# A change to a kernel

A Trainium2 kernel in raw Bass for eight cores. Each change is traced through the code before it is run; then its result is given, and at the end why.

## The inputs

From the reference program:

~~~python
kernel_name = 'mk_seq_postln_d1_jaxref_1024_a810b8'
def setup_inputs(seed: int = 0):
    np.random.seed(seed)
    _w = jnp.asarray
    def _L0_attn_setup():
        import jax, jax.numpy as jnp
        import numpy as np
        D_MODEL = 1024
        NUM_HEADS = 16
        B, S = (1, 4096)
        key = jax.random.key(seed)
        kx, kq, kk, kv, ko = jax.random.split(key, 5)
        std = (1.0 / D_MODEL) ** 0.5
        def trunc(k):
            return std * jax.random.truncated_normal(k, -3.0, 3.0, (D_MODEL, D_MODEL), dtype=jnp.float32)
        return {'x': jax.random.normal(kx, (B, S, D_MODEL), dtype=jnp.float32), 'W_Q': trunc(kq), 'W_K': trunc(kk), 'W_V': trunc(kv), 'W_O': trunc(ko)}
    _L0_attn_in = _L0_attn_setup()
    def _L0_ffn_setup():
        import jax, jax.numpy as jnp
        import numpy as np
        DIM = 1024
        HID = 2816
        E = 8
        TOP_K = 2
        EPS = 1e-06
        def _rmsnorm(x, w):
            var = jnp.mean(jnp.square(x), axis=-1, keepdims=True)
            return x * jax.lax.rsqrt(var + EPS) * w
        key = jax.random.key(seed)
        ks = jax.random.split(key, 5)
        x = jax.random.normal(ks[0], (4, 2048, DIM), dtype=jnp.float32)
        norm_weight = jnp.ones((DIM,), dtype=jnp.float32)
        router_weight = jax.random.normal(ks[1], (E, DIM), dtype=jnp.float32) * 0.02
        gate_up_weight = jax.random.normal(ks[2], (E, 2 * HID, DIM), dtype=jnp.float32) * (0.02 / np.sqrt(E))
        down_weight = jax.random.normal(ks[3], (E, DIM, HID), dtype=jnp.float32) * (0.02 / np.sqrt(E))
        residual_alpha = jnp.float32(1.0)
        return {'x': x, 'norm_weight': norm_weight, 'router_weight': router_weight, 'gate_up_weight': gate_up_weight, 'down_weight': down_weight, 'residual_alpha': residual_alpha}
    _L0_ffn_in = _L0_ffn_setup()
    _d = {
        "L0_attn_x": _L0_attn_in["x"],
        "L0_attn_W_Q": _L0_attn_in["W_Q"],
        "L0_attn_W_K": _L0_attn_in["W_K"],
        "L0_attn_W_V": _L0_attn_in["W_V"],
        "L0_attn_W_O": _L0_attn_in["W_O"],
        "L0_ffn_norm_weight": _L0_ffn_in["norm_weight"],
        "L0_ffn_router_weight": _L0_ffn_in["router_weight"],
        "L0_ffn_gate_up_weight": _L0_ffn_in["gate_up_weight"],
        "L0_ffn_down_weight": _L0_ffn_in["down_weight"],
        "L0_ffn_residual_alpha": _L0_ffn_in["residual_alpha"],
    }
    _x0 = _d["L0_attn_x"]
    _d["L0_attn_x"] = jax.random.normal(jax.random.fold_in(jax.random.key(seed), 1), (4, 4096, 1024), dtype=_x0.dtype)
    del _x0
    return _d
~~~

## The kernel

This version passes the check below. Parts that the changes do not touch are left out, as marked.

~~~python
import numpy as np
import concourse.bass as bass
import concourse.mybir as mybir
from concourse.bass_utils import run_bass_kernel_spmd
F32 = mybir.dt.float32
BF16 = mybir.dt.bfloat16
I32 = mybir.dt.int32
AF = mybir.ActivationFunctionType
ALU = mybir.AluOpType
AX = mybir.AxisListType
D = 1024
S = 4096
B = 4
HID = 2816
E = 8
TOK = 2048
HC = HID // 128
NT = TOK // 128
def steps_of(s):
    full = [[(c, 0, 512, 0)] for c in range(8 * s + 1)] + [[(8 * s + 4, 0, 512, 0)]]
    return full + [[(8 * s + 1, 128, 384, 0)], [(8 * s + 5, 128, 384, 0)],
                   [(8 * s + 2, 256, 256, 0), (8 * s + 6, 256, 256, 256)],
                   [(8 * s + 3, 384, 128, 0), (8 * s + 7, 384, 128, 128)]]
STEPS = [(s, k, p) for s in range(4) for k, p in enumerate(steps_of(s))]
NST = len(STEPS)
S0 = [sum(len(steps_of(x)) for x in range(s)) for s in range(5)]
NPAIR = 8
SHIFT = 36.0
LAST_ROW = {False: ("R", 7), True: ("R", 11)}
UNITS_AT = {
    (0, 4): [("K", 0)],
    (1, 4): [("K", 1)], (1, 6): [("K", 2)], (1, 8): [("K", 3)], (1, 10): [("K", 4)], (1, 12): [("K", 5)],
    (2, 4): [("K", 6)], (2, 5): [("R", 0)], (2, 6): [("K", 7)], (2, 7): [("R", 1)], (2, 8): [("Q", 0)], (2, 9): [("R", 2)],
    (2, 10): [("Q", 1)], (2, 11): [("R", 3)], (2, 12): [("Q", 2)], (2, 13): [("R", 4)], (2, 14): [("Q", 3)], (2, 15): [("R", 5)],
    (2, 16): [("V", 0)], (2, 17): [("R", 6)], (2, 18): [("R", 7)], (2, 19): [("V", 1)], (2, 21): [("V", 2)],
    (3, 4): [("R", 8)], (3, 5): [("V", 3)], (3, 6): [("R", 9)], (3, 8): [("R", 10)], (3, 9): [("V", 4)], (3, 10): [("R", 11)],
    (3, 13): [("V", 5)], (3, 14): [("B", 0)], (3, 17): [("V", 6)], (3, 21): [("V", 7)],
}
LN_STEPS = {1: (7, 9, 11, 13), 2: (8, 12, 16, 20), 3: (8, 12, 16, 20)}
WO_STEPS = {1: (4, 5, 6, 7, 8, 9, 10, 11), 2: (4, 6, 8, 10, 12, 14, 16, 18), 3: (4, 6, 8, 10, 12, 14, 16, 18)}
TR_STEPS = {5: 0, 7: 1, 9: 2, 11: 3, 13: 4, 15: 5, 17: 6, 19: 7}
LG_STEPS = {9: 0, 13: 1, 17: 2, 20: 3}
TAIL = [("W", 0, 24), ("T", 0, 16), ("W", 0, 25), ("T", 0, 17), ("W", 0, 26), ("W", 0, 27), ("L", 0, 8), ("T", 0, 18), ("N", 0, 12),
        ("T", 0, 19), ("W", 0, 28), ("W", 0, 29), ("L", 0, 9), ("T", 0, 20), ("N", 0, 13), ("T", 0, 21), ("W", 0, 30), ("W", 0, 31),
        ("L", 0, 10), ("T", 0, 22), ("N", 0, 14), ("T", 0, 23), ("T", 0, 24), ("L", 0, 11), ("T", 0, 25), ("N", 0, 15)] + [
            ("T", 0, 26), ("L", 0, 12), ("T", 0, 27), ("T", 0, 28), ("L", 0, 13), ("T", 0, 29), ("T", 0, 30), ("L", 0, 14), ("T", 0, 31), ("L", 0, 15)]
def units_at(j, s, k):
    if j < NPAIR - 1:
        return [(u, j + 1, 8 * (j % 2) + i if u == "V" else i) for u, i in UNITS_AT.get((s, k), [])
                if u != "V" or j < NPAIR - 2]
    out = []
    if s > 0 and k in WO_STEPS[s]:
        out.append(("W", 0, 8 * (s - 1) + WO_STEPS[s].index(k)))
    if s > 1 and k in TR_STEPS:
        out.append(("T", 0, 8 * (s - 2) + TR_STEPS[k]))
    if s > 1 and k in LG_STEPS:
        out.append(("L", 0, 4 * (s - 2) + LG_STEPS[k]))
    return out
def first_units():
    out = []
    for hw in range(8):
        out.append(("K", 0, hw))
        if hw % 2 == 0:
            out.append(("Q", 0, hw // 2))
        out += [("V", 0, 2 * hw), ("V", 0, 2 * hw + 1), ("R", 0, hw)]
        if hw % 2 == 0:
            out.append(("R", 0, 8 + hw // 2))
    return out + [("B", 0, 0)]
UNO = {}
UEND = []
for u_ in first_units():
    UNO[u_] = len(UNO)
NFIRST = len(UNO)
for j_ in range(NPAIR):
    for s_, k_, _ in STEPS:
        for u_ in units_at(j_, s_, k_):
            UNO[u_] = len(UNO)
        if k_ == S0[s_ + 1] - S0[s_] - 1:
            UEND.append(len(UNO))
for u_ in TAIL:
    if u_[0] != "N":
        UNO[u_] = len(UNO)
NUNIT = len(UNO)
ROWS = [u for u in UNO if u[0] == "R"]
ROWNO = {u: i for i, u in enumerate(ROWS)}
def token_index(half):
    return np.concatenate([np.arange(128) + 128 * (8 * w + 2 * i + half) for w in range(4) for i in range(4)])
NBIG, NSML = 8, 7
TILES = [(512 * i, 512) for i in range(NBIG)] + [(512 * NBIG + 256 * i, 256) for i in range(NSML)]
SLOTS = 512 * NBIG + 256 * NSML
ROWS0 = [sum(n // 128 for _, n in TILES[:i]) for i in range(len(TILES) + 1)]
RG = 18
RW = 28
NEV = 3
TURN_AT = [6, 10, 14, 18]
STG = [hc for hc in range(HC) if hc % 11 not in (1, 3, 5, 7, 9)]
NSTG = len(STG)
C_IOTA, C_TIE, C_THR, C_HC, C_LOW, C_ID2 = 0, 8, 16, 32, 54, 118
NCST = 120
def build_nc():
    nc = bass.Bass("TRN2", target_bir_lowering=False)
    xw = nc.dram_tensor("xw", [8 * 128, 8 * 512], F32, kind="ExternalInput").ap()
    xo = nc.dram_tensor("xo", [TOK, D], F32, kind="ExternalInput").ap()
    wqk = nc.dram_tensor("wqk", [8 * 128, 2 * D], F32, kind="ExternalInput").ap()
    wv = nc.dram_tensor("wv", [4 * 128, 8 * 256], F32, kind="ExternalInput").ap()
    wo = nc.dram_tensor("wo", [128, 8 * D], F32, kind="ExternalInput").ap()
    am = nc.dram_tensor("am", [128, 256], F32, kind="ExternalInput").ap()
    rtt = nc.dram_tensor("rtt", [128, 8 * E], F32, kind="ExternalInput").ap()
    nwt = nc.dram_tensor("nwt", [128, 8], F32, kind="ExternalInput").ap()
    idn = nc.dram_tensor("idn", [128, 128], F32, kind="ExternalInput").ap()
    blk = nc.dram_tensor("blk", [128, 2], F32, kind="ExternalInput").ap()
    nwb = nc.dram_tensor("nwb", [128, D], F32, kind="ExternalInput").ap()
    alb = nc.dram_tensor("alb", [128, 1], F32, kind="ExternalInput").ap()
    wgu = nc.dram_tensor("wgu", [E * HID, 2 * D], F32, kind="ExternalInput").ap()
    wdn = nc.dram_tensor("wdn", [E * HID, D], F32, kind="ExternalInput").ap()
    cst = nc.dram_tensor("cst", [128, NCST], F32, kind="ExternalInput").ap()
    tri = nc.dram_tensor("tri", [128, 256], F32, kind="ExternalInput").ap()
    xres = nc.dram_tensor("xres", [TOK, D], F32, kind="Internal").ap()
    xs = nc.dram_tensor("xs", [SLOTS, D], BF16, kind="Internal").ap()
    wgub = nc.dram_tensor("wgub", [E * NSTG * 128, 2 * D], BF16, kind="Internal").ap()
    wdnb = nc.dram_tensor("wdnb", [E * NSTG * 128, D], BF16, kind="Internal").ap()
    ys = nc.dram_tensor("ys", [SLOTS, D], F32, kind="Internal").ap()
    out = nc.dram_tensor("out", [TOK, D], F32, kind="ExternalOutput").ap()
    cur = [(nc.sbuf_base + 63) // 64 * 64]
    def place(name, shape, dt):
        off = (cur[0] + 63) // 64 * 64
        cur[0] = off + int(np.prod(shape[1:])) * (2 if dt == BF16 else 4)
        assert cur[0] <= nc.sbuf_top, name
        return nc.alloc_sbuf_tensor_at(name, shape, dt, offset=off).ap()
    def place_at(name, shape, dt, off):
        assert off + int(np.prod(shape[1:])) * (2 if dt == BF16 else 4) <= nc.sbuf_top, name
        return nc.alloc_sbuf_tensor_at(name, shape, dt, offset=off).ap()
    smalls = place("smalls", [128, 8], F32)
    stat = place("stat", [128, 10 * NT], F32)
    lgs = place("lgs", [128, NT * E], F32)
    cs = place("cs", [128, NCST], F32)
    trib = place("trib", [128, 256], BF16)
    alsb = place("alsb", [128, 1], F32)
    mbf = place("mbf", [128, NT * E], BF16)
    rs = [place(f"rs{i}", [128, 64], F32) for i in range(12)]
    pos1 = place("pos1", [128, NT], I32)
    pos2 = place("pos2", [128, NT], I32)
    widx = place("widx", [128, 15 * HC], I32)
    idb = place("idb", [128, 128], BF16)
    widxs = place("widxs", [128, 15 * NSTG], I32)
    zt = place("zt", [128, 256], BF16)
    cw1 = place("cw1", [128, NT], F32)
    cw2 = place("cw2", [128, NT], F32)
    amb = place("amb", [128, 256], BF16)
    blkb = place("blkb", [128, 2], BF16)
    ones2 = place("ones2", [2, 128], F32)
    wrt = place("wrt", [128, 8 * E], F32)
    nwtb = place("nwtb", [128, 8], F32)
    kqm = place("kqm", [2, 16], F32)
    bnd = [place(f"bnd{i}", [128, 4], F32) for i in range(2)]
    oY = (cur[0] + 63) // 64 * 64
    xsb = place("xsb", [128, 8 * 4096], BF16)
    y_sb = place("y_sb", [128, 8 * TOK], BF16)
    oK = (cur[0] + 63) // 64 * 64
    kT, qT, vv = [], [], []
    for i in range(2):
        kT.append(place(f"kT{i}", [128, S], BF16))
        qT.append(place(f"qT{i}", [128, TOK], BF16))
        vv.append(place(f"vv{i}", [128, 32 * 384], BF16))
    pt = [place(f"pt{i}", [128, 1024], BF16) for i in range(3)]
    oW = (cur[0] + 63) // 64 * 64
    wqkb = [place(f"wqkb{i}", [128, 2 * D], BF16) for i in range(2)]
    wvb = [place(f"wvb{i}", [128, 8 * 256], BF16) for i in range(2)]
    sq = [place(f"sq{i}", [128, 512], BF16) for i in range(2)]
    oL = (cur[0] + 63) // 64 * 64
    lnS = place("lnS", [128, 512], F32)
    rden = place("rden", [128, 512], F32)
    endA = cur[0]
    cur[0] = oY
    wob = place("wob", [128, 8 * D], BF16)
    xh = [place(f"xh{i}", [128, D], F32) for i in range(8)]
    xot = [place(f"xot{i}", [128, D], F32) for i in range(2)]
    nwsb = place("nwsb", [128, D], F32)
    ident = place("ident", [128, 128], F32)
    assert cur[0] <= oY + 8 * 4096 * 2
    ntok = place_at("ntok", [128, NT * D], BF16, oK)
    rw = [place_at(f"rw{i}", [128, NT * E], F32, oL + 512 * i) for i in range(8)]
    xhT = [place_at(f"xhT{i}", [128, D], F32, oW + 4096 * i) for i in range(2)]
    sqd1 = place_at("sqd1", [128, D], BF16, oW + 16384)
    cur[0] = oY
    xt = [place(f"xt{i}", [128, 8 * 512], BF16) for i in range(2)]
    hid = place("hid", [128, HC * 512], BF16)
    oG = (cur[0] + 63) // 64 * 64
    gu = [place(f"gu{i}", [128, 2 * D], BF16) for i in range(RG)]
# ... lines 190 to 200 left out
    sc = [nc.alloc_psum_tensor(f"sc{i}", [128, 1024], F32).ap() for i in range(2)]
    pa = [nc.alloc_psum_tensor(f"pa{i}", [128, 1024], F32).ap() for i in range(2)]
    pb = [t[:, h * 512:(h + 1) * 512] for t in sc + pa for h in range(2)]
    turned = pb[7].bitcast(BF16)
    def vones(buf, c, hh):
        o = c * 384 + hh // 2 * 192 + hh % 2 * 64
        return vv[buf][:, o:o + 128]
    def sem(name):
        return nc.alloc_semaphore(name=name)
# ... lines 210 to 215 left out
    l_rt = sem("l_rt")
    l_wot = sem("l_wot")
    l_nw = sem("l_nw")
    l_al = sem("l_al")
# ... lines 220 to 235 left out
    l_out = [sem(f"l_out{i}") for i in range(2)]
    p_u1 = sem("p_u1")
    p_qk = sem("p_qk")
    p_pv = sem("p_pv")
    p_rank = sem("p_rank")
    p_tr = sem("p_tr")
# ... lines 242 to 280 left out
    NQK = NPAIR * NST
    ST = [stat[:, i * NT:(i + 1) * NT] for i in range(10)]
    sA, sB, nmean, ssq, lnv, rstd, msq, lnm, r2s = ST[:9]
    def col(a, tt):
        return a[:, tt:tt + 1]
    def masked_no(n):
        j, i = n // NST, n % NST
        s, k, _ = STEPS[i]
        d = max(0, k - 8 * s + 1)
        return 32 * j + 8 * s + (0, 1, 2, 3, 4, 6, 8)[d]
    def unit_bank(slot, u):
        return pb[4 + 2 * ((slot + 1) % 2) + u % 2]
    def tensor_program(e):
        def unit(slot, key):
            kind, j, i = key
            u = UNO[key]
            o = unit_bank(slot, u)
            if u >= 2:
# ... lines 299 to 301 left out
            if kind == "K" or kind == "Q":
                hw = i if kind == "K" else 2 * i
                c0 = D if kind == "K" else 0
                e.wait_ge(l_wqk[j % 2], 16 * (j // 2 + 1))
                e.wait_ge(l_x[hw], 16)
# ... lines 307 to 309 left out
            elif kind == "V":
                g = j // 2 if j == 0 else (j + 1) // 2
                e.wait_ge(l_wv[g % 2], 16 * (g // 2 + 1))
                e.wait_ge(l_x[i // 2], 16)
# ... lines 314 to 335 left out
            elif kind == "L":
                e.wait_ge(v_u1, UNO[("T", 0, 2 * i + 1)] + 1)
                for dc in range(8):
                    m = e.matmul(o[:, 0:E], xhT[i % 2][:, dc * 128:(dc + 1) * 128], wrt[:, dc * E:(dc + 1) * E],
                                 start=(dc == 0), stop=(dc == 7))
            else:
                tt, half = i // 2, i % 2
                if i == 0:
                    e.wait_ge(l_wot, 16)
                if i % 8 == 0:
                    e.wait_ge(v_y, 2 * (4 * 7 + tt // 4 + 1))
                for ic in range(8):
                    m = e.matmul(o[:, :], y_sb[:, ic * TOK + tt * 128:ic * TOK + (tt + 1) * 128],
                                 wob[:, ic * D + half * 512:ic * D + half * 512 + 512], start=(ic == 0), stop=(ic == 7))
            m.then_inc(p_u1, 1)
        def scores(n):
            j, i = n // NST, n % NST
            s, k, parts = STEPS[i]
            if n >= 2:
                e.wait_ge(a_exp, n - 1)
            if i == 0:
                e.wait_ge(v_u1, max(UNO[("K", j, 7)], UNO[("Q", j, 3)]) + 1)
            for x, (c, q0, w, c0) in enumerate(parts):
                for hh in range(2):
# ... lines 360 to 363 left out
        def values(n):
            j, i = n // NST, n % NST
            s, k, parts = STEPS[i]
            slot = 4 * j + s
# ... lines 368 to 370 left out
            if k == 0:
                e.wait_ge(v_u1, UEND[slot - 1] if slot > 0 else NFIRST)
                if slot >= 2:
                    e.wait_ge(v_y, 2 * (slot - 1))
            last = i + 1 == S0[s + 1]
            for x, (c, q0, w, c0) in enumerate(parts):
                for hh in range(2):
                    m = e.matmul(pa[slot % 2][:, hh * 512 + q0:hh * 512 + 512], vones(j // 2 % 2, c, 2 * (j % 2) + hh),
                                 pt[n % 3][:, hh * 512 + c0:hh * 512 + c0 + w], start=(k == 0 and x == 0),
                                 stop=(last and x == len(parts) - 1))
            m.then_inc(p_pv, 1)
        e.wait_ge(v_const, 1)
        for key in first_units():
            unit(-1, key)
        scores(0)
        for n in range(NQK):
            j, i = n // NST, n % NST
            s, k, _ = STEPS[i]
            if n + 1 < NQK:
                scores(n + 1)
            for key in units_at(j, s, k):
                unit(4 * j + s, key)
            if n > 0:
                values(n - 1)
        values(NQK - 1)
        e.wait_ge(a_exp, NQK)
        for key in TAIL:
            if key[0] != "N":
# ... lines 399 to 403 left out
        def turn(r):
            e.wait_ge(l_row[r % 4], 16 * (r // 4 + 1))
            if r > 0:
                e.wait_ge(v_xt, r)
            for dc in range(8):
                m = e.transpose(turned[:, dc * 128:(dc + 1) * 128], xrow[r % 4][:, dc * 128:(dc + 1) * 128], idb[:, :])
            m.then_inc(p_tr, 1)
# ... lines 411 to 414 left out
        dn = 0
        for i, (base, n) in enumerate(TILES):
            x = xt[i % 2]
            e.wait_ge(v_xt, ROWS0[i + 1])
            for hc in range(HC):
                g = HC * i + hc
                e.wait_ge(l_gu[g % RG], 16 * (g // RG + 1))
                if g >= 2:
# ... lines 423 to 432 left out
                m.then_inc(p_u, 1)
                if i + 1 < len(TILES) and hc in TURN_AT[0:TILES[i + 1][1] // 128]:
                    turn(ROWS0[i + 1] + TURN_AT.index(hc))
            for tq in range(n // 128):
                for half in range(2):
                    if dn >= 3:
                        e.wait_ge(v_ev, dn - 2)
                    for hc in range(HC):
                        w = HC * i + hc
                        if tq == 0 and half == 0:
                            e.wait_ge(l_wd[w % RW], 16 * (w // RW + 1))
                            e.wait_ge(v_hid, w + 1)
                        m = e.matmul(pb[4 + dn % 3][:, :], hid[:, hc * 512 + tq * 128:hc * 512 + (tq + 1) * 128],
                                     wd[w % RW][:, half * 512:half * 512 + 512], start=(hc == 0), stop=(hc == HC - 1))
                    m.then_inc(p_d, 1)
                    dn += 1
    def scalar_program(e):
        def bound(j):
            b = bnd[j % 2]
            e.wait_ge(v_bm, j + 1)
            e.activation(b[:, 1:2], b[:, 0:1], AF.Ln, bias=smalls[:, 2:3]).then_inc(a_bl, 1)
            e.wait_ge(a_bl, j + 1)
            e.activation(b[:, 2:3], b[:, 1:2], AF.Exp, scale=0.5).then_inc(a_bd, 1)
        def denominator(slot):
            e.wait_ge(p_pv, slot // 4 * NST + S0[slot % 4 + 1])
            if slot >= 1:
                e.wait_ge(a_rl, slot)
            e.activation(lnS[0:64, :], pa[slot % 2][64:128, 0:512], AF.Ln).then_inc(a_lnl, 1)
            e.activation(lnS[64:128, :], pa[slot % 2][0:64, 512:1024], AF.Ln).then_inc(a_lnl, 1)
            e.wait_ge(a_lnl, 2 * slot + 2)
            if slot >= 1:
                e.wait_ge(v_y, 2 * slot)
            e.activation(rden[:, :], lnS[:, :], AF.Exp, scale=-1.0).then_inc(a_rl, 1)
# ... lines 466 to 478 left out
        bound(0)
        for n in range(NQK):
            j, i = n // NST, n % NST
            s, k, parts = STEPS[i]
            w = sum(p[2] for p in parts)
            e.wait_ge(p_qk, n + 1)
            if n >= 3:
                e.wait_ge(p_pv, n - 2)
            if i == 0:
                e.wait_ge(v_bound, j + 1)
            e.activation(pt[n % 3].rearrange("p (h q) -> p h q", h=2)[:, :, 0:w],
                         sc[n % 2].rearrange("p (h q) -> p h q", h=2)[:, :, 0:w], AF.Exp, scale=0.125,
                         bias=bnd[j % 2][:, 3:4]).then_inc(a_exp, 1)
            if k == 1 and n > 1:
                denominator(4 * j + s - 1)
            if (s, k) == (3, 17) and j < NPAIR - 1:
                bound(j + 1)
            if j == NPAIR - 1 and s > 0 and k in LN_STEPS[s]:
                moments(4 * (s - 1) + LN_STEPS[s].index(k))
        denominator(4 * NPAIR - 1)
        for tt in range(12, 16):
            moments(tt)
        n = 2 * NT
        e.wait_ge(v_lg, 1)
        e.activation(rw[1][:, :], rw[0][:, :], AF.Exp).then_inc(a_ue, 1)
        for i, (base, nn) in enumerate(TILES):
            for hc in range(HC):
                g = HC * i + hc
                e.wait_ge(p_g, g + 1)
                if g >= 2:
# ... lines 509 to 527 left out
    def vector_program(e):
        steps = [0]
        def step(op):
            steps[0] += 1
            op.then_inc(v_step, 1)
            e.wait_ge(v_step, steps[0])
# ... lines 534 to 542 left out
        def unit(slot, key):
            kind, j, i = key
            u = UNO[key]
            o = unit_bank(slot, u)
            e.wait_ge(p_u1, u + 1)
            if kind == "K":
                if j >= 2:
                    e.wait_ge(p_qk, (j - 1) * NST)
                e.tensor_copy(kT[j % 2][:, i * 512:(i + 1) * 512], o[:, :]).then_inc(v_u1, 1)
            elif kind == "Q":
                if j >= 2:
                    e.wait_ge(p_qk, (j - 1) * NST)
                e.tensor_copy(qT[j % 2][:, i * 512:(i + 1) * 512], o[:, :]).then_inc(v_u1, 1)
            elif kind == "V":
                g = j // 2 if j == 0 else (j + 1) // 2
                if g >= 2:
                    e.wait_ge(p_pv, 2 * (g - 1) * NST)
                e.tensor_copy(vv[g % 2][:, 2 * i * 384:(2 * i + 2) * 384].rearrange("p (c a w) -> p c a w", c=4, a=3)[:, :, 0:3:2, :],
                              o.rearrange("p (c a w) -> p c a w", c=4, a=2)).then_inc(v_u1, 1)
            elif kind == "R":
                if i == 0 and j > 0:
                    e.wait_ge(p_u1, UNO[("B", j - 1, 0)] + 1)
                e.tensor_reduce(kqm[:, i:i + 1], o[0:2, :], axis=AX.X, op=ALU.max).then_inc(v_u1, 1)
                if (kind, i) == LAST_ROW[j > 0]:
# ... lines 567 to 571 left out
            elif kind == "B":
                if j >= 2:
                    e.wait_ge(a_exp, (j - 1) * NST)
                e.tensor_reduce(bnd[j % 2][:, 0:1], o[:, 0:2], axis=AX.X, op=ALU.max).then_inc(v_u1, 1)
                e.engine_nop().then_inc(v_bm, 1)
            elif kind == "T":
                tt, half = i // 2, i % 2
                if tt >= 2:
                    e.wait_ge(p_u1, UNO[("L", 0, tt - 2)] + 1)
                e.tensor_copy(xhT[tt % 2][:, half * 512:half * 512 + 512], o[:, :]).then_inc(v_u1, 1)
            elif kind == "L":
                e.wait_ge(a_rstd, 2 * i + 2)
                e.tensor_scalar(lgs[:, i * E:(i + 1) * E], o[:, 0:E], col(r2s, i), None, ALU.mult).then_inc(v_u1, 1)
            else:
                tt, half = i // 2, i % 2
                if half == 0:
                    e.wait_ge(l_xo[tt % 2], 16 * (tt // 2 + 1))
                    if tt >= 8:
                        e.wait_ge(l_xres, 16 * (tt - 7))
                        e.wait_ge(p_u1, UNO[("T", 0, 2 * (tt - 8) + 1)] + 1)
                e.scalar_tensor_tensor(xh[tt % 8][:, half * 512:half * 512 + 512], o[:, :], 1.0,
                                       xot[tt % 2][:, half * 512:half * 512 + 512], ALU.mult, ALU.add,
                                       accum_out=col(sA if half == 0 else sB, tt)).then_inc(v_u1, 1)
                if half == 1:
                    e.wait_ge(v_u1, u + 1)
                    step(e.tensor_scalar(col(nmean, tt), col(sA, tt), col(sB, tt), -1.0 / D, ALU.add, ALU.mult))
                    e.engine_nop().then_inc(v_z1, 1)
        def minus_bound(j):
            e.wait_ge(a_bd, j + 1)
            e.tensor_scalar(bnd[j % 2][:, 3:4], bnd[j % 2][:, 2:3], -0.125, SHIFT, ALU.mult, ALU.add).then_inc(v_bound, 1)
        def weighted(slot):
            j, s = slot // 4, slot % 4
            e.wait_ge(a_rl, slot + 1)
            for hh in range(2):
                e.tensor_tensor(y_sb[hh * 64:(hh + 1) * 64, j * TOK + s * 512:j * TOK + (s + 1) * 512],
                                pa[slot % 2][hh * 64:(hh + 1) * 64, hh * 512:(hh + 1) * 512],
                                rden[hh * 64:(hh + 1) * 64, :], ALU.mult).then_inc(v_y, 1)
        def normed(tt):
            e.wait_ge(a_rstd, 2 * tt + 1)
            e.tensor_scalar(col(msq, tt), col(ssq, tt), col(rstd, tt), col(rstd, tt), ALU.mult, ALU.mult).then_inc(v_var, 1)
            e.tensor_scalar(xh[tt % 8][:, :], xh[tt % 8][:, :], col(nmean, tt), col(rstd, tt), ALU.add, ALU.mult).then_inc(v_xh, 1)
            e.wait_ge(a_rstd, 2 * tt + 2)
            e.wait_ge(v_xh, tt + 1)
            e.scalar_tensor_tensor(ntok[:, tt * D:(tt + 1) * D], xh[tt % 8][:, :], col(r2s, tt), nwsb[:, :],
                                   ALU.mult, ALU.mult).then_inc(v_ntok, 1)
# ... lines 617 to 620 left out
        e.wait_ge(l_am, 16)
        for n in range(NQK):
            j, i = n // NST, n % NST
            s, k, parts = STEPS[i]
            slot = 4 * j + s
            for x, (c, q0, w, c0) in enumerate(parts):
                if k >= 8 * s:
                    m0 = 0 if c % 8 < 4 else 128
                    e.wait_ge(a_exp, n + 1)
                    p3 = pt[n % 3].rearrange("p (h q) -> p h q", h=2)[:, :, c0:c0 + 128]
                    e.tensor_tensor(p3, p3, amb[:, m0:m0 + 128].unsqueeze(1).to_broadcast([128, 2, 128]), ALU.mult).then_inc(v_msk, 1)
            for key in units_at(j, s, k):
                unit(slot, key)
            if k == 2 and n > 2:
                weighted(slot - 1)
            if (s, k) == (3, 19) and j < NPAIR - 1:
                minus_bound(j + 1)
            if j == NPAIR - 1 and s == 0 and k == 3:
                e.wait_ge(l_nw, 16)
                e.wait_ge(l_rt, 32)
                for dc in range(8):
                    e.tensor_scalar(wrt[:, dc * E:(dc + 1) * E], wrt[:, dc * E:(dc + 1) * E], nwtb[:, dc:dc + 1], None, ALU.mult)
            if j == NPAIR - 1 and s > 0 and k in LN_STEPS[s]:
                normed(4 * (s - 1) + LN_STEPS[s].index(k))
        weighted(4 * NPAIR - 1)
        for key in TAIL:
            if key[0] == "N":
                normed(key[2])
            else:
                unit(32, key)
        e.wait_ge(v_u1, NUNIT)
        e.wait_ge(l_al, 16)
        step(e.tensor_scalar(alsb[:, :], alsb[:, :], -0.5, 2.0, ALU.max, ALU.min))
        step(e.tensor_scalar_mul(alsb[:, :], alsb[:, :], 0.5))
        def t3(a):
            return a.rearrange("p (t e) -> p t e", e=E)
        def over_e(a):
            return a.unsqueeze(2).to_broadcast([128, NT, E])
        def over_t(a):
            return a.unsqueeze(1).to_broadcast([128, NT, E])
        iota = cs[:, C_IOTA:C_IOTA + E]
        c16 = [rs[i][:, 0:NT] for i in range(8)]
# ... lines 663 to 668 left out
        step(e.scalar_tensor_tensor(t3(cand), t3(eq), -1000.0, over_t(iota), ALU.mult, ALU.add))
        step(e.tensor_reduce(c16[1], t3(cand), axis=AX.X, op=ALU.min))
        step(e.tensor_tensor(t3(mk1), t3(cand), over_e(c16[1]), ALU.is_equal))
        step(e.scalar_tensor_tensor(pp2[:, :], mk1[:, :], -2.0, u[:, :], ALU.mult, ALU.add))
        step(e.tensor_reduce(c16[2], t3(pp2), axis=AX.X, op=ALU.max))
        step(e.tensor_tensor(t3(eq), t3(pp2), over_e(c16[2]), ALU.is_equal))
        step(e.scalar_tensor_tensor(t3(cand), t3(eq), -1000.0, over_t(iota), ALU.mult, ALU.add))
        step(e.tensor_reduce(c16[3], t3(cand), axis=AX.X, op=ALU.min))
        step(e.tensor_tensor(t3(mk2), t3(cand), over_e(c16[3]), ALU.is_equal))
        e.tensor_tensor(mbf[:, :], mk1[:, :], mk2[:, :], ALU.add).then_inc(v_m, 1)
# ... lines 679 to 688 left out
        for d in (1, 2, 4, 8):
            e.tensor_copy(nxt[:, 0:d * E], cur_[:, 0:d * E])
            step(e.tensor_tensor(nxt[:, d * E:], cur_[:, d * E:], cur_[:, 0:(NT - d) * E], ALU.add))
            cur_, nxt = nxt, (sb if nxt is sa else sa)
        step(e.tensor_tensor(rank[:, :], rank[:, :], cur_[:, :], ALU.add))
        step(e.tensor_tensor(rank[:, :], rank[:, :], tot[:, :], ALU.subtract))
        cnt = cur_[:, (NT - 1) * E:NT * E]
        def s8(i):
            return rs[i][:, 0:E]
        full, rem, key, tmp, give, cf, sm, cum = [s8(i) for i in range(8)]
        lim, dif = s8(8), s8(9)
# ... lines 700 to 729 left out
        step(e.tensor_reduce(tex[:, 8:15], rw[7][:, 64:120].rearrange("p (a b) -> p a b", a=7), axis=AX.X, op=ALU.add))
        step(e.tensor_scalar(tex[:, 8:15], tex[:, 8:15], 7.0, None, ALU.min))
        step(e.scalar_tensor_tensor(widxs.rearrange("p (a b) -> p a b", a=15), tex.unsqueeze(2).to_broadcast([128, 15, NSTG]), float(NSTG * 128),
                                    cs[:, C_HC:C_HC + NSTG].unsqueeze(1).to_broadcast([128, 15, NSTG]), ALU.mult, ALU.add))
        e.scalar_tensor_tensor(widx.rearrange("p (a b) -> p a b", a=15), tex.unsqueeze(2).to_broadcast([128, 15, HC]), float(HID),
                               cs[:, C_HC:C_HC + HC].unsqueeze(1).to_broadcast([128, 15, HC]), ALU.mult, ALU.add).then_inc(v_idx, 1)
        step(e.tensor_tensor(tmp, cum, sm, ALU.subtract))
        step(e.tensor_scalar(tmp, tmp, 256.0, 512.0 * NBIG, ALU.mult, ALU.add))
        step(e.tensor_tensor(tmp, tmp, lim, ALU.subtract))
        step(e.tensor_tensor(dif, tmp, key, ALU.subtract))
# ... lines 740 to 748 left out
        step(e.tensor_copy(pos1[:, :], rs[0][:, 0:NT]))
        e.tensor_copy(pos2[:, :], rs[1][:, 0:NT]).then_inc(v_pos, 1)
        def turned_out(i, tq):
            n = TILES[i][1]
            e.wait_ge(p_tr, ROWS0[i] + tq + 1)
            if i >= 2:
                e.wait_ge(p_u, HC * (i - 1))
            e.tensor_copy(xt[i % 2][:, 0:8 * n].rearrange("p (c t) -> p c t", c=8)[:, :, tq * 128:(tq + 1) * 128],
                          turned.rearrange("p (c t) -> p c t", c=8)).then_inc(v_xt, 1)
        for tq in range(4):
            turned_out(0, tq)
        dn = 0
        for i, (base, n) in enumerate(TILES):
            for hc in range(HC):
                g = HC * i + hc
                e.wait_ge(a_sil, g + 1)
                e.wait_ge(p_u, g + 1)
                if i > 0 and hc == 0:
                    e.wait_ge(p_d, 2 * ROWS0[i])
                e.tensor_mul(hid[:, hc * 512:hc * 512 + n], sil[g % 2][:, 0:n], pb[2 + g % 2][:, 0:n]).then_inc(v_hid, 1)
                if i + 1 < len(TILES) and hc in TURN_AT[0:TILES[i + 1][1] // 128]:
                    turned_out(i + 1, TURN_AT.index(hc))
            for tq in range(n // 128):
                for half in range(2):
                    r = dn // 2
                    e.wait_ge(p_d, dn + 1)
                    if half == 0 and r >= NEV:
                        e.wait_ge(l_ys[r % NEV], 16 * (r // NEV))
                    e.tensor_copy(ev[r % NEV][:, half * 512:half * 512 + 512], pb[4 + dn % 3][:, :]).then_inc(v_ev, 1)
                    dn += 1
        def shift(tt):
            k = tt % 3
            e.wait_ge(a_rstd, 2 * NT + tt + 1)
            e.tensor_tensor(rs[4][:, k:k + 1], rs[0][:, 2 * k:2 * k + 1], rs[3][:, k:k + 1], ALU.mult).then_inc(v_rstd, 1)
        for tt in range(NT):
            k = tt % 3
            e.wait_ge(l_xr[k], 16 * (tt // 3 + 1))
            e.wait_ge(l_y1[k], 16 * (tt // 3 + 1))
            if tt >= 3:
                e.wait_ge(a_out, tt - 2)
            step(e.scalar_tensor_tensor(zb[k][:, :], y1[k][:, :], cw1[:, tt:tt + 1], xr[k][:, :], ALU.mult, ALU.add))
            e.wait_ge(l_y2[k], 16 * (tt // 3 + 1))
            step(e.scalar_tensor_tensor(zb[k][:, :], y2[k][:, :], cw2[:, tt:tt + 1], zb[k][:, :], ALU.mult, ALU.add,
                                        accum_out=rs[5][:, k:k + 1]))
            e.engine_nop().then_inc(v_z, 1)
            e.tensor_scalar(rs[0][:, 2 * k:2 * k + 1], rs[5][:, k:k + 1], -1.0 / D, None, ALU.mult).then_inc(v_mean, 1)
            if tt >= 1:
                shift(tt - 1)
        shift(NT - 1)
    def gpsimd_program(e):
        def load_wqk(j):
            e.dma_start(out=wqkb[j % 2][:, :], in_=wqk[j * 128:(j + 1) * 128, :]).then_inc(l_wqk[j % 2], 16)
        def load_wv(g):
            e.dma_start(out=wvb[g % 2][:, :], in_=wv[g * 128:(g + 1) * 128, :]).then_inc(l_wv[g % 2], 16)
        def load_x(hw):
            e.dma_start(out=xsb[:, hw * 4096:(hw + 1) * 4096], in_=xw[hw * 128:(hw + 1) * 128, :]).then_inc(l_x[hw], 16)
        def stage(i):
            ex, k, part = i // (2 * NSTG), i // 2 % NSTG, i % 2
            r0, r1 = (ex * HC + STG[k]) * 128, (ex * NSTG + k) * 128
            if part == 0:
                e.dma_start(out=wgub[r1:r1 + 128, :], in_=wgu[r0:r0 + 128, :]).then_inc(l_stg, 16)
            else:
                e.dma_start(out=wdnb[r1:r1 + 128, :], in_=wdn[r0:r0 + 128, :]).then_inc(l_stg, 16)
        load_wqk(0)
        load_x(0)
        load_wv(0)
        load_x(1)
        e.dma_start(out=blkb[:, :], in_=blk[:, :]).then_inc(l_blk, 16)
        for hw in range(2, 8):
            load_x(hw)
        e.dma_start(out=amb[:, :], in_=am[:, :]).then_inc(l_am, 16)
        e.dma_start(out=trib[:, :], in_=tri[:, :]).then_inc(l_tri, 16)
        e.dma_start(out=idb[:, :], in_=idn[:, :]).then_inc(l_idb, 16)
        load_wqk(1)
        load_wv(1)
        def square(key):
            _, j, i = key
            r = ROWNO[key]
            src = UNO[("K", j, i)] if i < 8 else UNO[("Q", j, i - 8)]
            e.wait_ge(v_u1, src + 1)
            if r >= 2:
                e.wait_ge(p_u1, UNO[ROWS[r - 2]] + 1)
            t = kT[j % 2][:, i * 512:(i + 1) * 512] if i < 8 else qT[j % 2][:, (i - 8) * 512:(i - 7) * 512]
            e.tensor_tensor(sq[r % 2][:, :], t, t, ALU.mult).then_inc(g_sq, 1)
        for key in ROWS[0:12]:
            square(key)
        staged = 0
        for n in range(NQK):
            j, i = n // NST, n % NST
            s, k, _ = STEPS[i]
            if staged < 2 * E * NSTG and n % 2 == 1:
                e.wait_ge(p_pv, n)
                stage(staged)
                staged += 1
            for kind, jn, i in units_at(j, s, k):
                if kind == "K" or kind == "Q":
                    square(("R", jn, i if kind == "K" else 8 + i))
                if (kind, i) == ("Q", 3) and jn <= NPAIR - 2:
                    load_wqk(jn + 1)
                    if jn % 2 == 0 and jn + 2 <= 6:
                        e.wait_ge(p_u1, UNO[("V", jn - 2, 15)] + 1)
                        load_wv(jn // 2 + 1)
        e.wait_ge(p_u1, UNO[("K", 7, 7)] + 1)
        e.wait_ge(p_u1, UNO[("Q", 7, 3)] + 1)
        e.dma_start(out=wob.rearrange("p (c n) -> p c n", c=8), in_=wo.rearrange("p (c n) -> p c n", c=8)).then_inc(l_wot, 16)
        e.wait_ge(v_idx, 1)
        e.wait_ge(l_xres, 16 * NT)
        def rows_of(g, table, staged):
            i, hc = g // HC, g % HC
            if hc in STG:
                k = NSTG * i + STG.index(hc)
                return staged, widxs[:, k:k + 1]
            return table, widx[:, g:g + 1]
        def load_gu(g):
            if g >= RG:
                e.wait_ge(p_u, g - RG + 1)
            table, rows = rows_of(g, wgu, wgub)
            e.indirect_dma_start(out=gu[g % RG][:, :], out_offset=None, in_=table,
                                 in_offset=bass.IndirectOffsetOnAxis(ap=rows, axis=0)).then_inc(l_gu[g % RG], 16)
        def load_wd(w):
            if w >= RW:
                i = (w - RW) // HC
                e.wait_ge(p_d, 2 * ROWS0[i + 1])
            table, rows = rows_of(w, wdn, wdnb)
            e.indirect_dma_start(out=wd[w % RW][:, :], out_offset=None, in_=table,
                                 in_offset=bass.IndirectOffsetOnAxis(ap=rows, axis=0)).then_inc(l_wd[w % RW], 16)
        e.wait_ge(v_pos, 1)
        e.wait_ge(l_zero, 16)
        for tt in range(NT):
            for pos in (pos1, pos2):
                e.indirect_dma_start(out=xs, out_offset=bass.IndirectOffsetOnAxis(ap=pos[:, tt:tt + 1], axis=0),
                                     in_=ntok[:, tt * D:(tt + 1) * D], in_offset=None).then_inc(l_sc, 16)
        e.wait_ge(l_sc, 16 * 2 * NT)
        e.wait_ge(l_stg, 16 * 2 * E * NSTG)
        NG = HC * len(TILES)
        w = 0
        for g in range(NG):
            load_gu(g)
            while w < NG and w <= g - HC // 2:
                load_wd(w)
                w += 1
        while w < NG:
            load_wd(w)
            w += 1
        for k in range(NEV):
            e.wait_ge(l_ys[k], 16 * len(range(k, ROWS0[-1], NEV)))
        for tt in range(NT):
            if tt >= 3:
                e.wait_ge(v_z, tt - 2)
            e.indirect_dma_start(out=y1[tt % 3][:, :], out_offset=None, in_=ys,
                                 in_offset=bass.IndirectOffsetOnAxis(ap=pos1[:, tt:tt + 1], axis=0)).then_inc(l_y1[tt % 3], 16)
            e.indirect_dma_start(out=y2[tt % 3][:, :], out_offset=None, in_=ys,
                                 in_offset=bass.IndirectOffsetOnAxis(ap=pos2[:, tt:tt + 1], axis=0)).then_inc(l_y2[tt % 3], 16)
    def sync_program(e):
        e.dma_start(out=cs[:, :], in_=cst[:, :]).then_inc(l_cst, 16)
        e.wait_ge(v_const, 1)
        e.wait_ge(l_x[7], 16)
        e.dma_start(out=xs.rearrange("(p r) (a b) -> p (r a) b", p=128, b=256),
                    in_=zt.unsqueeze(1).to_broadcast([128, SLOTS // 128 * 4, 256])).then_inc(l_zero, 16)
        e.dma_start(out=alsb[:, :], in_=alb[:, :]).then_inc(l_al, 16)
        e.dma_start(out=wrt[:, :], in_=rtt[:, :]).then_inc(l_rt, 16)
        e.dma_start(out=nwtb[:, :], in_=nwt[:, :]).then_inc(l_rt, 16)
        e.wait_ge(p_u1, UNO[("K", 7, 7)] + 1)
        e.wait_ge(p_u1, UNO[("Q", 7, 3)] + 1)
        e.dma_start(out=nwsb[:, :], in_=nwb[:, :]).then_inc(l_nw, 16)
        e.dma_start(out=ident[:, :], in_=idn[:, :]).then_inc(l_idn, 16)
        for i in range(2):
            e.dma_start(out=xot[i][:, :], in_=xo[i * 128:(i + 1) * 128, :]).then_inc(l_xo[i], 16)
        for tt in range(NT):
            if tt + 2 < NT:
                e.wait_ge(v_z1, tt + 1)
                e.dma_start(out=xot[tt % 2][:, :], in_=xo[(tt + 2) * 128:(tt + 3) * 128, :]).then_inc(l_xo[tt % 2], 16)
            e.wait_ge(v_xh, tt + 1)
            e.dma_start(out=xres[tt * 128:(tt + 1) * 128, :], in_=xh[tt % 8][:, :]).then_inc(l_xres, 16)
        def load_rows(i):
            base, n = TILES[i]
            for tq in range(n // 128):
                r = ROWS0[i] + tq
                if r >= 4:
                    e.wait_ge(p_tr, r - 3)
                e.dma_start(out=xrow[r % 4][:, :], in_=xs[base + tq * 128:base + (tq + 1) * 128, :]).then_inc(l_row[r % 4], 16)
        e.wait_ge(l_sc, 16 * 2 * NT)
        e.wait_ge(l_xres, 16 * NT)
        load_rows(0)
        load_rows(1)
        for i, (base, n) in enumerate(TILES):
            if i + 2 < len(TILES):
                load_rows(i + 2)
            for tq in range(n // 128):
                r = ROWS0[i] + tq
                e.wait_ge(v_ev, 2 * (r + 1))
                e.dma_start(out=ys[base + tq * 128:base + (tq + 1) * 128, :], in_=ev[r % NEV][:, :]).then_inc(l_ys[r % NEV], 16)
        e.wait_ge(p_u, HC * len(TILES))
        for tt in range(NT + 2):
            if tt < NT:
                if tt >= 3:
                    e.wait_ge(v_z, tt - 2)
                e.dma_start(out=xr[tt % 3][:, :], in_=xres[tt * 128:(tt + 1) * 128, :]).then_inc(l_xr[tt % 3], 16)
            if tt >= 2:
                o = tt - 2
                e.wait_ge(a_out, o + 1)
                e.dma_start(out=out[o * 128:(o + 1) * 128, :], in_=outsb[o % 2][:, :]).then_inc(l_out[o % 2], 16)
        e.wait_ge(l_out[0], 16 * 8)
        e.wait_ge(l_out[1], 16 * 8)
    with nc.Block() as block:
        @block.sync
        def _(e):
            sync_program(e)
        @block.gpsimd
        def _(e):
            gpsimd_program(e)
        @block.vector
        def _(e):
            vector_program(e)
        @block.scalar
        def _(e):
            scalar_program(e)
        @block.tensor
        def _(e):
            tensor_program(e)
    return nc
def kernel(L0_attn_x, L0_attn_W_Q, L0_attn_W_K, L0_attn_W_V, L0_attn_W_O,
           L0_ffn_norm_weight, L0_ffn_router_weight, L0_ffn_gate_up_weight,
# ... lines 972 to 975 left out
    wv = np.ascontiguousarray(np.asarray(L0_attn_W_V, np.float32).reshape(4, 256, 8, 128).transpose(0, 3, 2, 1)).reshape(4 * 128, 8 * 256)
    wo = np.ascontiguousarray(np.asarray(L0_attn_W_O, np.float32).reshape(D, 8, 128).transpose(2, 1, 0)).reshape(128, 8 * D)
    rtt = np.ascontiguousarray(np.asarray(L0_ffn_router_weight, np.float32).reshape(E, 8, 128).transpose(2, 1, 0)).reshape(128, 8 * E)
    nwt = np.ascontiguousarray(np.asarray(L0_ffn_norm_weight, np.float32).reshape(8, 128).T)
# ... lines 980 to 982 left out
    alb = np.ascontiguousarray(np.broadcast_to(np.asarray(L0_ffn_residual_alpha, np.float32).reshape(1, 1), (128, 1)))
    g6 = np.asarray(L0_ffn_gate_up_weight, np.float32).reshape(E, 2, HC, 128, 8, 128)
    wgu = np.ascontiguousarray(g6.transpose(0, 2, 5, 1, 4, 3)).reshape(E * HID, 2 * D)
    wdn = np.ascontiguousarray(np.asarray(L0_ffn_down_weight, np.float32).transpose(0, 2, 1)).reshape(E * HID, D)
# ... lines 987 to 989 left out
    cst[:, C_THR:C_THR + 8] = np.arange(8)
    cst[:, C_HC:C_HC + HC] = np.arange(HC) * 128 + np.arange(128)[:, None]
    cst[:, C_LOW:C_LOW + 64] = np.tril(np.ones((E, E))).reshape(1, 64)
    cst[0:2, C_ID2:C_ID2 + 2] = np.eye(2)
# ... lines 994 to 997 left out
    for c in range(8):
# ... lines 999 to 1003 left out
        in_maps.append({
            "xw": xw, "xo": np.ascontiguousarray(x[b][own]), "wqk": wqk, "wv": wv, "wo": wo, "am": am,
            "rtt": rtt, "nwt": nwt, "idn": idn, "blk": blk,
            "nwb": nwb, "alb": alb, "wgu": wgu, "wdn": wdn, "cst": cst, "tri": tri,
# ... lines 1008 to 1010 left out
    for c in range(8):
        outp[c // 2, token_index(c % 2)] = res.results[c]["out"]
    return outp
~~~

## The check

Each version is built for the chip and then run in the instruction-level simulator with its race detector on. The run must end, and the outputs must be finite and agree with the reference within bounds. A version can fail by a data race, a semaphore race, a deadlock, NaN or inf, wrong values, a read of memory that it has not written, or a refusal by the build. The simulator fills memory that was never written with NaN and refuses most reads of bytes that still belong to an earlier tile.

## Change 1, to the kernel above

~~~diff
--- before.py
+++ after.py
@@ -86,14 +86,15 @@
 def token_index(half):
     return np.concatenate([np.arange(128) + 128 * (8 * w + 2 * i + half) for w in range(4) for i in range(4)])
 NBIG, NSML = 8, 7
-TILES = [(512 * i, 512) for i in range(NBIG)] + [(512 * NBIG + 256 * i, 256) for i in range(NSML)]
+ORDER = [0] + [t for i in range(NSML) for t in (i + 1, NBIG + i)]
+TILES = [(512 * t, 512) if t < NBIG else (512 * NBIG + 256 * (t - NBIG), 256) for t in ORDER]
 SLOTS = 512 * NBIG + 256 * NSML
 ROWS0 = [sum(n // 128 for _, n in TILES[:i]) for i in range(len(TILES) + 1)]
 RG = 18
 RW = 28
 NEV = 3
 TURN_AT = [6, 10, 14, 18]
-STG = [hc for hc in range(HC) if hc % 11 not in (1, 3, 5, 7, 9)]
+STG = [hc for hc in range(HC) if hc not in (1, 5, 9, 13, 16, 20)]
 NSTG = len(STG)
 C_IOTA, C_TIE, C_THR, C_HC, C_LOW, C_ID2 = 0, 8, 16, 32, 54, 118
 NCST = 120
@@ -836,8 +837,13 @@
         for n in range(NQK):
             j, i = n // NST, n % NST
             s, k, _ = STEPS[i]
-            if staged < 2 * E * NSTG and n % 2 == 1:
-                e.wait_ge(p_pv, n)
+            if n == (NPAIR - 1) * NST:
+                e.wait_ge(p_u1, UNO[("K", 7, 7)] + 1)
+                e.wait_ge(p_u1, UNO[("Q", 7, 3)] + 1)
+                e.dma_start(out=wob.rearrange("p (c n) -> p c n", c=8), in_=wo.rearrange("p (c n) -> p c n", c=8)).then_inc(l_wot, 16)
+            while staged < min((n + 1) * 2 * E * NSTG // (NQK - 24), 2 * E * NSTG):
+                if n > 0:
+                    e.wait_ge(p_pv, n)
                 stage(staged)
                 staged += 1
             for kind, jn, i in units_at(j, s, k):
@@ -848,17 +854,15 @@
                     if jn % 2 == 0 and jn + 2 <= 6:
                         e.wait_ge(p_u1, UNO[("V", jn - 2, 15)] + 1)
                         load_wv(jn // 2 + 1)
-        e.wait_ge(p_u1, UNO[("K", 7, 7)] + 1)
-        e.wait_ge(p_u1, UNO[("Q", 7, 3)] + 1)
-        e.dma_start(out=wob.rearrange("p (c n) -> p c n", c=8), in_=wo.rearrange("p (c n) -> p c n", c=8)).then_inc(l_wot, 16)
         e.wait_ge(v_idx, 1)
         e.wait_ge(l_xres, 16 * NT)
         def rows_of(g, table, staged):
             i, hc = g // HC, g % HC
             if hc in STG:
-                k = NSTG * i + STG.index(hc)
+                k = NSTG * ORDER[i] + STG.index(hc)
                 return staged, widxs[:, k:k + 1]
-            return table, widx[:, g:g + 1]
+            k = HC * ORDER[i] + hc
+            return table, widx[:, k:k + 1]
         def load_gu(g):
             if g >= RG:
                 e.wait_ge(p_u, g - RG + 1)
~~~

### Trace

1. The diff, hunk by hunk.
 - Hunk 1: `ORDER` interleaves big and small tiles. `TILES` and `ROWS0` follow it, in both the size and base of each position. `STG` goes from 12 to 16 chunks, so `NSTG`=16, which touches `wgub`, `wdnb`, `widxs` and the `l_stg` total.
 - Hunk 2: staging is paced by `while staged < min(...)`. It waits on `p_pv` at any n>0. The `wob` load moves to n = 7*NST.
 - Hunk 3: the old `wob` load and its two `p_u1` waits go. `rows_of` indexes `widxs` and `widx` through `ORDER[i]`.

2. ORDER by hand: [0], then (1,8),(2,9),...,(7,14), giving 0,1,8,2,9,3,10,4,11,5,12,6,13,7,14. That is 15 entries, each tile once. Bases are 512t below 8, else 4096+256(t-8). Position 2 is (4096,256), position 3 is (1024,512), and the last is (5632,256). Together they cover 0..5888 = `SLOTS`. `ROWS0` = 0,4,8,10,14,16,...,46.

3. Are the expert tables still matched? `tex` column a belongs to tile a in natural order, and `512.0 * NBIG` in the position arithmetic refers to slot addresses, which did not move. The gather at position 2 uses columns 22*8+hc of `widx` and 16*8+k of `widxs`: tile 8, base 4096. `load_rows` and the `ys` store take `base` from the same `TILES[i]`. They agree.

4. Staged rows. STG drops 1,5,9,13,16,20 from 22, leaving 16. `stage(i)` writes row block (ex*16+k)*128 from chunk `STG[k]`. `widxs` holds tex*2048 + k*128 + p, because `cs[:, C_HC:C_HC + NSTG]` is columns 32..47, inside the 22 columns C_HC fills. i runs 0..255: ex = i//32, k = i//2%16; the last is ex 7, k 15, part 1. Readers wait `e.wait_ge(l_stg, 16 * 2 * E * NSTG)` = 4096, exactly 256 DMAs of 16. An intermediate value is never used, so completion order among them does not matter.

5. Do all 256 get issued? NST = 6+14+22+30 = 72 and NQK = 576. The bound is (n+1)*256//552: 0 at n=0 and n=1, 1 at n=2, 128 at n=275, 256 at n=551. At most one per trip, and all before the loop ends. The cast from F32 to BF16 stays on the GpSimd queue, where the Trainium skill's DMA page places casting copies.

6. Can the wait `e.wait_ge(p_pv, n)`, now possible at even n, form a cycle with `square`? On TensorE, trip n runs `scores(n+1)`, units, then `values(n-1)`, which brings `p_pv` to n. So GpSimd at trip n needs TensorE through the units of trip n. An R unit there needs its square from an earlier GpSimd trip. K0 at (0,4) precedes R0 at (2,5); K6 at (2,4) precedes R6 at (2,17); K7 at (2,6) precedes R7 at (2,18); Q0 at (2,8) precedes R8 at (3,4); Q3 at (2,14) precedes R11 at (3,10). Each square comes strictly earlier.

7. The opposite direction: square r waits for R row r-2. K2 at (1,6) holds GpSimd until TensorE does R0 at (2,5), whose square is already issued; K3 needs R1 (2,7), K6 needs R4 (2,13), Q2 needs R8 (3,4), Q3 needs R9 (3,6). Every such wait is on a row whose square is older, so TensorE can always reach it. GpSimd lags and its next `p_pv` waits are already met. `load_wqk(jn+1)` follows Q3 and is needed only at (0,4) of the next pair; TensorE gets there without another GpSimd instruction between. No cycle is found.

8. Pair 7: trips 504..551 stage with `p_pv` waits. TensorE runs W, T and L units there. W0 is at (1,4), n = 504+6+4 = 514, and waits `e.wait_ge(l_wot, 16)`. GpSimd issues `wob` at n=504, before any wait above `p_pv` 503. Were it still after the loop, the waits up to 551 would block it behind W0; the move removes that cycle. From there T needs `ident` and W needs `xot`, both loaded by sync.

9. Is `wob` at oY safe over `xsb`? The bytes are the first 16384 of `xsb`. Readers are K, Q and V units. V runs for jn up to 6 (`j < NPAIR - 2`), the last in pair 5. K(7,7) is at (2,6) and Q(7,3) at (2,14) of pair 6. Both `p_u1` waits travel with the moved DMA, and the Trainium skill's TensorE page says matmuls complete in program order, so these counts cover every reader. The DMAs into `xsb` landed before those units (`e.wait_ge(l_x[hw], 16)`). Closed. The rebinding of `i` inside the units loop comes after its use in that trip, and pair 7 yields no K or Q kinds.

10. Mixed tile sizes in the row pipeline. At sync trip i, `load_rows(i + 2)` with four rows needs `p_tr` = ROWS0[i+3]-4 = ROWS0[i+2]: all of position i+1 turned, which happens in position i's hc loop, before any `ys` store of position i is needed. At i=1: position 3 has rows 10..13 and needs `p_tr` up to 10; position 2's rows 8 and 9 are turned at hc 6 and 10 of position 1. With two rows the need is two smaller. Last trip: position 14 is rows 44,45, needing 42. Each `xrow` slot is reused only after its turn.

11. A 256 tile followed by a 512 tile: does `xt` or `hid` hold stale or live columns? `xt[i%2]` is rewritten after `e.wait_ge(p_u, HC * (i - 1))`, the end of position i-2, and TensorE waits `v_xt` = ROWS0[i+1] before reading. `hid` is written after `p_d` = 2*ROWS0[i], i.e. all previous down products, for exactly n columns. The down loop reads n//128 blocks. Both hold.

12. `load_wd` for w=28..49 waits `p_d` 2*ROWS0[1]=8; for w=50, 2*ROWS0[2]=16; for the last, w=329, i=13 and 2*ROWS0[14]=88 of 92. These follow `ROWS0` in any order, and its issue point still depends on g alone. The `ev` slots and final `l_ys` totals use r and 46 rows, a running count.

13. Space: `widxs` grows from 720 to 960 bytes, 192 after 64-byte rounding. First-phase total: small tensors 10560, then 98304 for `xsb` and `y_sb`, 73728 for kT, qT and vv, 6144 for pt, 22528 for the rest: 211264 against the roughly 212992 usable, 1728 spare before any offset of `sbuf_base`. The second-phase placements are partly left out; xt, hid, gu and wd take 169984 of 200704 after oY. No overflow shows.

14. Left out are the middle scalar lines and the gate/up matmul bodies, where `nn` and `n` are used. The forecast is a pass. The riskiest new access is the `wob` load over `xsb`, closed by `e.wait_ge(p_u1, UNO[("Q", 7, 3)] + 1)`; the remaining doubt is the tight space and those unseen lines.

Verdict before the run: it passes the check (chance of passing: 88 in 100).

### Result

The version passed the check. It also gave the right result on a Trainium2 chip.

## Why change 1 passed

A near version deadlocked:

~~~text
DeadlockException: Deadlock detected!
simulate(): machine quiescent with 5 timeline(s) still parked — deadlock:
  Core 0: PE waits for PL, PL waits for PE.
  Core 0: PE is stuck at I-16568 (EventSemaphore, just before kernel.py:349): l_wot (Sem116) is 0 and must be >= 16. PL I-1345 (DMACopy, kernel.py:855) would add 16, but comes 38 instructions after I-1307, where PL is stuck.
  Core 0: PL is stuck at I-1307 (EventSemaphore, just before kernel.py:810): p_pv (Sem195) is 513 and must be >= 515. PE I-16580 (Matmult, kernel.py:379) would add 1, but comes 12 instructions after I-16568, where PE is stuck; 62 more instructions would add to it.
[cut]
~~~

From that version to this one:

~~~diff
--- before.py
+++ after.py
@@ -838,4 +838,8 @@
             j, i = n // NST, n % NST
             s, k, _ = STEPS[i]
+            if n == (NPAIR - 1) * NST:
+                e.wait_ge(p_u1, UNO[("K", 7, 7)] + 1)
+                e.wait_ge(p_u1, UNO[("Q", 7, 3)] + 1)
+                e.dma_start(out=wob.rearrange("p (c n) -> p c n", c=8), in_=wo.rearrange("p (c n) -> p c n", c=8)).then_inc(l_wot, 16)
             while staged < min((n + 1) * 2 * E * NSTG // (NQK - 24), 2 * E * NSTG):
                 if n > 0:
@@ -851,7 +855,4 @@
                         e.wait_ge(p_u1, UNO[("V", jn - 2, 15)] + 1)
                         load_wv(jn // 2 + 1)
-        e.wait_ge(p_u1, UNO[("K", 7, 7)] + 1)
-        e.wait_ge(p_u1, UNO[("Q", 7, 3)] + 1)
-        e.dma_start(out=wob.rearrange("p (c n) -> p c n", c=8), in_=wo.rearrange("p (c n) -> p c n", c=8)).then_inc(l_wot, 16)
         e.wait_ge(v_idx, 1)
         e.wait_ge(l_xres, 16 * NT)
~~~

The place most exposed was the `wob` load against the longer staging. In pair 7 the first W unit stands at step (1,4), n = 504 + 6 + 4 = 514, and TensorE there executes `e.wait_ge(l_wot, 16)` before `values(513)`. So `p_pv` cannot pass 513 until `wob` has landed.

The new `while staged < min(...)` keeps staging up to n = 551, each time behind `e.wait_ge(p_pv, n)`. In the near version the load still stood after the loop. By the bound, 238 stages have been issued by the end of trip n = 514 and number 239 falls at n = 515, so GpSimd waits for 515. The message names exactly this: `p_pv` "is 513 and must be >= 515", `l_wot` "is 0 and must be >= 16", and the load 38 instructions later, which recounts as 18 stages of a wait and a DMA plus two waits.

The line that holds it is `if n == (NPAIR - 1) * NST:`, which issues the load at n = 504, ahead of that trip's `p_pv` wait. The rule comes from code and message: an instruction behind an unmet wait on one engine's stream is never issued. The older kernel was safe because its 192 stages, on odd n, ended at n = 383. The moved load keeps both `p_u1` waits that guard `xsb`.

The trace in hindsight. The forecast was right. Step 8 decided it: it placed W0 at n = 514 and said the load would block if it still stood after the loop, a cycle that the near version's run shows. Steps 6, 7 and 9 give the reasons for the rest of the queue order and for overwriting `xsb`; the passing run bears them out. Step 13's space doubt is settled by the build; its second-phase sum takes the size of `wd`, whose placement is left out, from how `wd` is used. Step 14's doubt about unseen matmul and scalar lines with mixed tile sizes is settled by the result, on simulator and chip.

To carry over. When paced waits on one engine's stream are extended to later trips, list every load queued behind them and find the first consumer of each. The load must be issued before the first wait whose count needs that consumer to have passed.
